# A change to a kernel

A Trainium2 kernel in raw Bass. Each change is traced through the code before it is run; then its result is given, and at the end why.

## The inputs

The reference program's inputs, by name, type and shape:

~~~text
x: float32 [16, 512, 256]
ctx_1024: float32 [16, 1601, 256]
mask_BxS2_bk0: bool [16, 1601]
L0_xattn_Wq: float32 [256, 256]
L0_xattn_Wkv: float32 [256, 512]
L0_xattn_Wp: float32 [256, 256]
L0_xattn_bp: float32 [256]
L0_xattn_ln_g: float32 [16]
L0_xattn_ln_b: float32 [16]
L0_ffn_U1: float32 [256, 64]
L0_ffn_V1: float32 [64, 1024]
L0_ffn_b1: float32 [1024]
L0_ffn_U2: float32 [1024, 64]
L0_ffn_V2: float32 [64, 256]
L0_ffn_b2: float32 [256]
L1_xattn_Wq: float32 [256, 16]
L1_xattn_bq: float32 [16]
L1_xattn_Wk: float32 [256, 16]
L1_xattn_bk: float32 [16]
L1_xattn_Wv: float32 [256, 16]
L1_xattn_bv: float32 [16]
L1_xattn_Wout: float32 [256, 256]
L1_xattn_bout: float32 [256]
L1_ffn_phi: float32 [256, 64, 32]
L1_ffn_W: float32 [64, 256, 256]
L1_ffn_b: float32 [64, 256]
~~~

## The kernel

This version passes the check below. Parts that the changes do not touch are left out, as marked.

~~~python
from contextlib import ExitStack
import concourse.bass as bass
from concourse import mybir
ALU = mybir.AluOpType
ACT = mybir.ActivationFunctionType
AX = mybir.AxisListType
F32 = mybir.dt.float32
BF16 = mybir.dt.bfloat16
I32 = mybir.dt.int32
P = 128
B, S, D = 16, 512, 256
NK = 1601
QT = S // P
# ... lines 14 to 17 left out
G = H // HG
TT = KC + QT
NP = 6 * HD
NR = NP + 3
PW = -(-NK // 4)
RANK, FF = 64, 1024
FC = FF // P
# ... lines 25 to 31 stand in the diff
def transpose_bank_uses():
    order = []
    stack = lambda g: [("stack", g, u) for u in range(10)]
    order += stack(0) + stack(1) + [("max", 0, u) for u in range(2)]
    for g in range(G):
        if g > 0:
            order.append(("out", g - 1, 0))
# ... lines 39 to 46 left out
def layers(nc, x, ctx_in, mask, w, x3_d, xn_d, xnT_d, y_d, out):
    with ExitStack() as keep:
        sbk = lambda name, shape, dt=F32: keep.enter_context(nc.sbuf_tensor(name, shape, dt))
        ident = sbk("ident", [P, P])
        psum = keep.enter_context(nc.psum_tensor("psum", [P, 8, 512], F32))
        stage_one(nc, x, ctx_in, mask, w, x3_d, xn_d, xnT_d, ident, psum)
        stage_two(nc, w, x3_d, xn_d, xnT_d, y_d, out, ident, psum)
# ... lines 54 to 66 left out
def stage_one(nc, x, ctx_d, mask, w, x3_d, xn_d, xnT_d, ident, psum):
    with ExitStack() as st:
        sb = lambda name, shape, dt=F32: st.enter_context(nc.sbuf_tensor(name, shape, dt))
        sem = lambda name: st.enter_context(nc.semaphore(name))
        bank = [psum[:, i, :] for i in range(8)]
        identb = sb("identb", [P, P], BF16)
# ... lines 73 to 115 left out
        xw = sb("xw", [P, QT, D])
        xv = sb("xv", [P, QT, D])
        xn = sb("xn", [P, QT, D])
# ... lines 119 to 206 left out
        stored = sem("stored")
        POOL_STEPS = 2 * G
        NW = 32
        block = st.enter_context(nc.Block())
        @block.sync
        def _(sp):
# ... lines 213 to 262 left out
        def _(pool):
            pool.memset(ident[:, :], 0.0).then_inc(ident_made, 1)
            pool.wait_ge(ident_made, 1)
            pool.affine_select(out=ident[:, :], in_=ident[:, :], compare_op=ALU.not_equal, fill=1.0,
                               base=0, pattern=[[-1, P]], channel_multiplier=1).then_inc(ident_made, 1)
# ... lines 268 to 301 left out
            def tail(b):
                def base(k, dst, src, bias):
# ... lines 304 to 315 left out
        def _(pe):
            mm = nc.tensor.matmul
# ... lines 318 to 394 left out
            tb = bank[6].bitcast(BF16)
# ... lines 396 to 597 left out
        def _(act):
            fn = nc.scalar.activation
# ... lines 600 to 605 left out
            def queries(b):
                act.wait_ge(q_mm, b + 1)
                fn(kraw[:, KC:KC + 4, :].rearrange("p (n a) d -> p n (a d)", n=2), psum[:, 4:6, :],
                   ACT.Copy).then_inc(q_raw, 1)
            def head(b):
                def context(c):
# ... lines 612 to 618 left out
                    fn(kraw[0:m, c, :], src[0:m, 0:D], ACT.Copy).then_inc(kv_raw, 1)
                def norm():
                    act.wait_ge(sq_summed, b * (KC + 1) + KC + 1)
                    fn(rstd[:, :, :], ssq[:, :, :], ACT.Sqrt, bias=eps[:, 0:1], scale=1.0 / HD).then_inc(head_std, 1)
# ... lines 623 to 643 left out
            tb = bank[6].bitcast(BF16)
            def stack_evac(b, g, u):
# ... lines 646 to 652 left out
                fn(dst, tb[0:NP, 0:n], ACT.Copy).then_inc(t_free, 1)
            def max_evac(b, g, u):
                act.wait_ge(t_full, b * USES + USE["max", g, u] + 1)
                fn(qst[g % 3][96:NR, 2 * u:2 * u + 2, :].rearrange("p a q -> p (a q)"), tb[96:NR, 0:2 * S],
                   ACT.Copy).then_inc(t_free, 1)
            def attention(b):
                for g in range(G):
                    for c in range(KC):
                        m = key_rows(c)
                        for i in range(2):
# ... lines 663 to 665 left out
                            fn(probs[0:m, (2 * c + i) % 4, :].rearrange("p (a q) -> p a q", a=2),
                               psum[0:m, 2 * i:2 * i + 2, :], ACT.Exp, scale=float(HD) ** 0.5).then_inc(s_exp, 1)
# ... lines 668 to 676 left out
                    fn(o_sb[:, :], bank[7], ACT.Copy).then_inc(o_copied, 1)
# ... lines 678 to 680 left out
            def tail(b):
                def layer_norm_std(k):
                    act.wait_ge(ln_var, b * 3 + k)
                    fn(std[:, :], mv[:, :, 1], ACT.Sqrt, bias=eps[:, 0:1]).then_inc(ln_std, 1)
                def ffn_rank():
                    act.wait_ge(ffn_mm, b * 2 + 1)
                    fn(pT, bank[2][0:RANK, :], ACT.Copy).then_inc(ffn_act, 1)
                def ffn(f):
                    if f < FC:
                        act.wait_ge(h_mm, b * FC + f + 1)
                        fn(hT[:, f, :], bank[f % 2], ACT.Gelu_apprx_tanh, bias=b1c[:, f:f + 1]).then_inc(h_act, 1)
                def ffn_out():
                    act.wait_ge(ffn_mm, b * 2 + 2)
                    fn(pT, bank[3][0:RANK, :], ACT.Copy).then_inc(ffn_act, 1)
                    layer_norm_std(2)
                def layer_one_queries():
                    act.wait_ge(q1_mm, b + 1)
                    fn(q1T[0:A1, :], bank[2][0:A1, :], ACT.Identity, bias=bq[:, 0:1], scale=1.0 / A1).then_inc(q1_act, 1)
                def score_std():
                    act.wait_ge(sc_var, b + 1)
                    fn(sg[:, :], mv1[:, :, 1], ACT.Sqrt, scale=NK / (NK - 1.0)).then_inc(sc_std, 1)
                def layer_one(c):
# ... lines 703 to 707 left out
                        act.wait_ge(pv1_mm, b * KC + c - 7)
                    fn(probs[0:m, c % 4, (c // 4 % 2) * 512:(c // 4 % 2 + 1) * 512], bank[c % 2][0:m, :],
                       ACT.Exp, bias=maskcol[0:m, c:c + 1]).then_inc(s1_exp, 1)
                def layer_one_out():
                    act.wait_ge(pv1_mm, b * KC + KC)
                    fn(o_sb[:, :], bank[3], ACT.Copy).then_inc(o_copied_1, 1)
# ... lines 714 to 722 stand in the diff
                         "out": layer_one_out, "x3T": store}
                steps.update({("ffn", f): (lambda f=f: ffn(f)) for f in range(FC + 2)})
                steps.update({("s1", c): (lambda c=c: layer_one(c)) for c in range(KC + 2)})
                return steps
            first_norm(0)
            queries(0)
            run_woven(None, head(0))
            attention(0)
            with act.Fori(1, B) as b:
# ... lines 732 to 734 left out
        @block.vector
        def _(dve):
            v = nc.vector
            steps = [0]
            def setup(ins):
                steps[0] += 1
                ins.then_inc(setup_dve, 1)
# ... lines 742 to 757 left out
            for k in range(2):
                for n, wt in ((k, wq[:, k, :]), (2 + k, wkv[:, k, 0:D])):
                    wh = wt.rearrange("p (h d) -> p h d", h=H)
                    setup(v.tensor_reduce(mean_w[:, n, :], wh, AX.X, ALU.add))
                    setup(v.tensor_scalar(mean_w[:, n, :], mean_w[:, n, :], 1.0 / HD, None, ALU.mult))
# ... lines 763 to 777 left out
            v.tensor_scalar(maskb[0:KL, KC - 1, :], bank[0][0:KL, (KC - 1) * B:KC * B],
                            -1e-32, None, ALU.mult).then_inc(setup_dve, 1)
            dve.wait_ge(setup_dve, SETUP_DVE + 1)
            dve.sem_inc(t_free, 1)
            dve.sem_inc(xnT_ready, 1)
            def linker(signal, b, steps):
                count = [0]
                def link(ins):
                    count[0] += 1
                    ins.then_inc(signal, 1)
                    dve.wait_ge(signal, b * steps + count[0])
                return link, count
            def layer_norm(src, dst, stats, moments, root, inverse, var, dev, n, ready, link):
                for t in range(QT):
                    ins = v.bn_stats(stats[:, t, :], src[:, t, :])
                link(ins)
                v.tensor_copy(inverse[:, :], stats[:, :, 0])
                for t in range(QT):
                    ins = v.bn_aggr(moments[:, t, :], stats[:, t, :])
                ins.then_inc(var, 1)
                dve.wait_ge(dev, n)
                link(v.reciprocal(inverse[:, :], root[:, :]))
                for t in range(QT):
                    ins = v.tensor_scalar(dst[:, t, :], src[:, t, :], moments[:, t, 0:1], inverse[:, t:t + 1],
                                          ALU.subtract, ALU.mult)
                ins.then_inc(ready, 1)
            def first_norm(b):
                link, count = linker(first_step, b, FIRST_STEPS)
# ... lines 806 to 810 left out
            def head(b):
                link, count = linker(head_step, b, HEAD_STEPS)
# ... lines 813 to 823 left out
                def square_sum(c):
                    m = key_rows(c)
                    dve.wait_ge(kv_raw, b * KC + c + 1)
                    v.tensor_reduce(ssq[0:m, c, :], sq[0:m, c % 4, :].rearrange("p (h d) -> p h d", h=H),
                                    AX.X, ALU.add).then_inc(sq_summed, 1)
# ... lines 829 to 878 left out
            def minus_maximum(b, g, link):
# ... lines 880 to 886 left out
                v.tensor_tensor(mxp[:, :, 2], mxr[:, :], mxp[:, :, 1], ALU.subtract).then_inc(mx_ready, 1)
            def attention(b):
                link, count = linker(attention_step, b, ATTENTION_STEPS)
                def heads_out(g):
# ... lines 891 to 893 left out
                    for t in range(QT):
                        ins = v.tensor_tensor(
# ... lines 896 to 898 left out
                    ins.then_inc(t_free, 1)
# ... lines 900 to 911 left out
            def tail(b):
                link, count = linker(tail_step, b, TAIL_STEPS)
                def heads_transposed():
                    dve.wait_ge(attn_tr, b + 1)
                    dve.wait_ge(stored, 1 + b * 48)
                    v.tensor_copy(xnT[:, :, :], psum[:, 0:2, :]).then_inc(attnT_ready, 1)
                def residual_and_norm(dst, k):
                    dve.wait_ge(proj_mm, b * 3 + k)
                    dve.wait_ge(x_based, 1 + b * 3 + k)
                    for i in range(2):
                        half = dst[:, 2 * i:2 * i + 2, :].rearrange("p t d -> p (t d)")
                        ins = v.tensor_tensor(half, bank[2 + i], half, ALU.add)
                    ins.then_inc(x_new, 1)
# ... lines 925 to 938 left out
                def scale_queries():
                    dve.wait_ge(sc_stat, b * 16 + 16)
                    v.tensor_copy(rs[:, :], st1[:, :, 0, 0])
                    for t in range(QT):
                        ins = v.bn_aggr(mv1[:, t, :], st1[:, t, :, :].rearrange("p a b -> p (a b)"))
                    ins.then_inc(sc_var, 1)
# ... lines 945 to 950 left out
                    v.scalar_tensor_tensor(out=qa[:, :, 2 * A1], in0=mv1[:, :, 0], scalar=-1.0, in1=rs[:, :],
                                           op0=ALU.mult, op1=ALU.mult).then_inc(qa_ready, 1)
# ... lines 953 to 955 left out
                def layer_one_out():
                    dve.wait_ge(proj_mm, b * 3 + 3)
                    dve.wait_ge(x_based, 1 + b * 3 + 3)
                    for t in range(QT):
                        ins = v.reciprocal(rs[:, t:t + 1], bank[t][:, D:D + 1])
                    link(ins)
                    for t in range(QT):
                        ins = v.scalar_tensor_tensor(out=xw[:, t, :], in0=bank[t][:, 0:D], scalar=rs[:, t:t + 1],
                                                     in1=xw[:, t, :], op0=ALU.mult, op1=ALU.add)
                    ins.then_inc(x_new, 1)
                    dve.wait_ge(x_new, b * 3 + 3)
                    layer_norm(xw, xn, bst, mv, std, rs, ln_var, ln_std, b * 3 + 3, xn_ready, link)
                steps = {"attnT": heads_transposed, "proj": lambda: residual_and_norm(xw, 1),
# ... lines 969 to 972 left out
                return steps, count
            def woven(tail_of, head_of):
# ... lines 975 to 977 left out
                assert tc is None or tc[0] == TAIL_STEPS, tc
                assert hc is None or hc[0] == HEAD_STEPS, hc
# ... lines 980 to 982 left out
            with dve.Fori(1, B) as b:
                woven(b - 1, b)
                attention(b)
            woven(B - 1, None)
SETUP_DVE = 19 + 1 + 12 + 4 + 4 + 1 + 1
FIRST_STEPS = 2
HEAD_STEPS = 1 + 6 + 4
ATTENTION_STEPS = 2 * 3 + 3 * 4 + G
# ... lines 991 to 1277 stand in the diff
        'L1_xattn_Wout', 'L1_xattn_bout', 'L1_ffn_phi', 'L1_ffn_W', 'L1_ffn_b']
def kernel(**inputs):
    import numpy as _np
    import concourse.bacc as _bacc
    from concourse import mybir as _mybir
    from concourse.bass_utils import run_bass_kernel_spmd as _run
    nc = _bacc.Bacc("TRN2", target_bir_lowering=False, num_devices=1)
    arrays, args = {}, {}
    for name in _INS:
# ... lines 1287 to 1290 left out
        args[name] = nc.dram_tensor(f"in_{name}", a.shape, _mybir.dt.from_np(a.dtype), kind="ExternalInput").ap()
    out = nc.dram_tensor("out_0", (B, S, D), F32, kind="ExternalOutput").ap()
    x3_d = nc.dram_tensor("x3_scratch", (B, S, D), F32, kind="Internal").ap()
    xn_d = nc.dram_tensor("xn_scratch", (B, S, D), F32, kind="Internal").ap()
    xnT_d = nc.dram_tensor("xnT_scratch", (B, P, 2, S), F32, kind="Internal").ap()
    y_d = nc.dram_tensor("y_scratch", (B, NS, D), F32, kind="Internal").ap()
    layers(nc, args["x"], args["ctx_1024"], args["mask_BxS2_bk0"], args, x3_d, xn_d, xnT_d, y_d, out)
    r = _run(nc, [arrays], core_ids=[0])
    return r.results[0]["out_0"]
~~~

## The check

Each version is built for the chip and then run in the instruction-level simulator with its race detector on. The run must end, and the outputs must be finite and agree with the reference within bounds. A version can fail by a data race, a semaphore race, a deadlock, NaN or inf, wrong values, a read of memory that it has not written, or a refusal by the build. The simulator fills memory that was never written with NaN and refuses most reads of bytes that still belong to an earlier tile. The race detector takes semaphore waits and drains, with what follows from them, as order. Queue order serves between TensorE's matmuls and transposes, except in the row-tile case below; on another engine it does not order a compute instruction's write after an earlier compute instruction's read, whatever the distance. It also counts as data races, when nothing orders them, two engines on one PSUM bank and 32-partition quadrant, reads included; two matmuls from different row tiles of one tiling mode into one bank and quadrant; and two Pool instructions in which different Q7 cores both read or both write the same 16 partitions, the cores being counted from each operand's start partition. A wait on an engine's compute instruction covers its earlier compute instructions. Most reads of SBUF or PSUM bytes last written under another tensor's name are refused, padding included.

## Change 1, to the kernel above

~~~diff
--- before.py
+++ after.py
@@ -25,7 +25,6 @@
 A1 = 16
 NS, SP_, NE = 2048, 32, 64
 R1 = 65
-SC = 256
 EPS = 1e-5
 def key_rows(c):
     return P if c < KC - 1 else KL
@@ -714,9 +713,9 @@
                     layer_norm_std(3)
                 def store():
                     act.wait_ge(x_new, b * 3 + 3)
-                    act.dma_start(x3_d[b].rearrange("(t p) d -> p t d", p=P), xw[:, :, :]).then_inc(stored, 16)
+                    act.dma_start(x3_d[b].rearrange("(p t) d -> p t d", t=QT), xw[:, :, :]).then_inc(stored, 16)
                     act.wait_ge(xn_ready, b * 3 + 3)
-                    act.dma_start(xn_d[b].rearrange("(t p) d -> p t d", p=P), xn[:, :, :]).then_inc(stored, 16)
+                    act.dma_start(xn_d[b].rearrange("(p t) d -> p t d", t=QT), xn[:, :, :]).then_inc(stored, 16)
                     act.wait_ge(xnT_ready, 1 + b * 3 + 3)
                     act.dma_start(xnT_d[b], xnT[:, :, :]).then_inc(stored, 16)
                 steps = {"proj": lambda: layer_norm_std(1), "u1": ffn_rank, "v2": ffn_out, "q1": layer_one_queries, "qtr": score_std,
@@ -991,287 +990,389 @@
 TAIL_STEPS = 3 * 2 + 1 + 2 + 1
 def stage_two(nc, w, x3_d, xn_d, xnT_d, y_d, out, ident, psum):
     phi_d = w["L1_ffn_phi"].rearrange("(k p) n q -> p k (n q)", p=P)
-    NC = NS // SC
+    SL = P
+    NSL = NS // SL
+    EN = SL // SP_
+    RING = 10
+    AHEAD = RING - QT
+    PAIRS = B // 2
+    TILES = NSL * QT
+    LAG = 2
     with ExitStack() as st:
         sb = lambda name, shape, dt=F32: st.enter_context(nc.sbuf_tensor(name, shape, dt))
         sem = lambda name: st.enter_context(nc.semaphore(name))
         bank = [psum[:, i, :] for i in range(8)]
-        negs = sb("negs", [P, B, QT])
-        onesr = sb("onesr", [1, P])
         xT = sb("xT", [P, B, 2, S])
-        NT = B * NC
-        with ExitStack() as s2:
-            sb2 = lambda name, shape, dt=F32: s2.enter_context(nc.sbuf_tensor(name, shape, dt))
-            sem2 = lambda name: s2.enter_context(nc.semaphore(name))
-            disp = sb2("disp", [P, QT, B, SC])
-            phi = sb2("phi", [P, 2, SC])
-            we = sb2("we", [P, SC // SP_, 2, D])
-            be = sb2("be", [P, 2, D])
-            bm = sb2("bm", [P, SC])
-            bsum = sb2("bsum", [P, SC])
-            mxs = sb2("mxs", [P, B])
-            xnb = sb2("xnb", [P, 2, QT, D])
-            slT = sb2("slT", [P, 2, 2, SC])
-            ysb = sb2("ysb", [P, 2, 2, D])
-            x_in = sem2("x_in2")
-            par_in = sem2("par_in")
-            l_mm = sem2("l_mm")
-            l_copied = sem2("l_copied")
-            first = sem2("first")
-            shifted = sem2("shifted")
-            exped = sem2("exped")
-            summed = sem2("summed")
-            normed = sem2("normed")
-            dstep = sem2("dstep")
-            xn_in = [sem2(f"xn_in{i}") for i in range(2)]
-            sl_mm = sem2("sl_mm")
-            sl_copied = sem2("sl_copied")
-            y_mm = sem2("y_mm")
-            y_ready = sem2("y_ready")
-            y_stored = [sem2(f"y_stored{i}") for i in range(2)]
-            block = s2.enter_context(nc.Block())
-            EN = SC // SP_
-            @block.sync
-            def _(sp):
-                for b4 in range(4):
-                    sp.dma_start(xT[:, 4 * b4:4 * b4 + 4, :, :],
-                                 xnT_d[4 * b4:4 * b4 + 4].rearrange("b p k s -> p b k s")).then_inc(x_in, 16)
-                with sp.Fori(0, NC) as s:
-                    sp.wait_ge(y_ready, 1 + s * B)
-                    sp.dma_start(phi[:, :, :], phi_d[:, :, bass.ds(s * SC, SC)]).then_inc(par_in, 16)
-                    sp.dma_start(we[:, :, :, :], w["L1_ffn_W"][bass.ds(s * EN, EN)].rearrange(
-                        "n (k p) e -> p n k e", p=P)).then_inc(par_in, 16)
-                    for i in range(EN):
-                        sp.dma_start(be[32 * (i % 4):32 * (i % 4) + 32, i // 4, :],
-                                     w["L1_ffn_b"][bass.ds(s * EN + i, 1), :].broadcast_to((SP_, D)))\
-                            .then_inc(par_in, 16)
-                    for b in range(B):
-                        if b >= 2:
-                            sp.wait_ge(sl_mm, 1 + s * B + b - 1)
-                        sp.dma_start(xnb[:, b % 2, :, :], xn_d[b].rearrange("(t p) d -> p t d", p=P))\
-                            .then_inc(xn_in[b % 2], 16)
-            @block.gpsimd
-            def _(pool):
-                with pool.Fori(0, NC) as s:
-                    for t in range(QT):
-                        pool.wait_ge(summed, s * QT + t + 1)
-                        pool.tensor_tensor(disp[:, t, :, :], disp[:, t, :, :],
-                                           bsum[:, None, :].broadcast_to((P, B, SC)), ALU.mult).then_inc(normed, 1)
-            @block.tensor
-            def _(pe):
-                mm = nc.tensor.matmul
-                pe.wait_ge(x_in, 64)
-                pe.sem_inc(sl_mm, 1)
-                with pe.Fori(0, NC) as s:
-                    pe.wait_ge(par_in, (s + 1) * 16 * (2 + EN))
-                    for t in range(QT):
-                        for bb in range(B // 2):
-                            n = t * B // 2 + bb
-                            if n >= 4:
-                                pe.wait_ge(l_copied, s * QT * B // 2 + n - 3)
-                            for a in range(2):
-                                for k in range(2):
-                                    last = mm(bank[n % 4][:, a * SC:(a + 1) * SC],
-                                              xT[:, 2 * bb + a, k, t * P:(t + 1) * P], phi[:, k, :],
-                                              start=(k == 0), stop=(k == 1))
-                            last.then_inc(l_mm, 1)
-                    pe.wait_ge(normed, s * QT + QT)
-                    def slots(b):
-                        pe.wait_ge(xn_in[b % 2], (s * (B // 2) + b // 2 + 1) * 16)
-                        if b >= 1:
-                            pe.wait_ge(sl_copied, s * B + b)
-                        for h in range(2):
-                            for t in range(QT):
-                                last = mm(bank[4 + h][:, 0:SC], xnb[:, b % 2, t, h * P:(h + 1) * P],
-                                          disp[:, t, b, :], start=(t == 0), stop=(t == QT - 1))
-                        last.then_inc(sl_mm, 1)
-                    def experts(b):
-                        pe.wait_ge(sl_copied, s * B + b + 1)
-                        if b >= 1:
-                            pe.wait_ge(y_ready, 1 + s * B + b)
-                        for a in range(SC // P):
-                            for k in range(2):
-                                for j in range(4):
-                                    c0 = a * P + 32 * j
-                                    last = mm(bank[6 + a][32 * j:32 * j + 32, 0:D], slT[:, b % 2, k, c0:c0 + 32],
-                                              we[:, 4 * a + j, k, :], start=(k == 0), stop=(k == 1),
-                                              skip_group_check=True)
-                        last.then_inc(y_mm, 1)
-                    slots(0)
-                    for b in range(B):
-                        if b + 1 < B:
-                            slots(b + 1)
-                        experts(b)
-            @block.scalar
-            def _(act):
-                fn = nc.scalar.activation
-                for i in range(2):
-                    act.sem_inc(y_stored[i], 1)
-                with act.Fori(0, NC) as s:
-                    def store_y(b):
-                        act.wait_ge(y_ready, 1 + s * B + b + 1)
-                        act.dma_start(y_d[b, bass.ds(s * SC, SC), :].rearrange("(a p) e -> p a e", p=P),
-                                      ysb[:, b % 2, :, :]).then_inc(y_stored[b % 2], 16)
-                    act.wait_ge(sl_mm, 1 + s * B)
-                    for t in range(QT):
-                        for bb in range(B // 2):
-                            n = t * B // 2 + bb
-                            act.wait_ge(l_mm, s * QT * B // 2 + n + 1)
-                            fn(disp[:, t, 2 * bb:2 * bb + 2, :].rearrange("p a n -> p (a n)"), bank[n % 4],
-                               ACT.Copy).then_inc(l_copied, 1)
-                        if t >= 1:
-                            act.wait_ge(shifted, s * QT + t)
-                            fn(disp[:, t - 1, :, :], disp[:, t - 1, :, :], ACT.Exp).then_inc(exped, 1)
-                    act.wait_ge(shifted, s * QT + QT)
-                    fn(disp[:, QT - 1, :, :], disp[:, QT - 1, :, :], ACT.Exp).then_inc(exped, 1)
-                    for b in range(B):
-                        act.wait_ge(sl_mm, 1 + s * B + b + 1)
-                        if b >= 2:
-                            act.wait_ge(y_mm, s * B + b - 1)
-                        for h in range(2):
-                            e = fn(slT[:, b % 2, h, :], bank[4 + h][:, 0:SC], ACT.Copy)
-                        e.then_inc(sl_copied, 1)
-                        if b >= 1:
-                            store_y(b - 1)
-                    store_y(B - 1)
-                for i in range(2):
-                    act.wait_ge(y_stored[i], 1 + 16 * NT // 2)
-            @block.vector
-            def _(dve):
-                v = nc.vector
-                v.memset(onesr[:, :], 1.0)
-                v.memset(negs[:, :, :], -3.0e38).then_inc(first, 1)
-                dve.wait_ge(first, 1)
-                dve.sem_inc(y_ready, 1)
-                PER = QT * 3
-                with dve.Fori(0, NC) as s:
-                    count = [0]
-                    def link(ins):
-                        count[0] += 1
-                        ins.then_inc(dstep, 1)
-                        dve.wait_ge(dstep, s * PER + count[0])
-                    def shift(t):
-                        dve.wait_ge(l_copied, s * QT * B // 2 + (t + 1) * B // 2)
-                        v.tensor_reduce(mxs[:, :], disp[:, t, :, :], AX.X, ALU.max)
-                        link(v.tensor_reduce(bm[:, :], disp[:, t, :, :].rearrange("p b n -> p n b"), AX.X, ALU.max))
-                        v.tensor_tensor(disp[:, t, :, :], disp[:, t, :, :],
-                                        bm[:, None, :].broadcast_to((P, B, SC)), ALU.subtract).then_inc(shifted, 1)
-                        link(v.tensor_tensor(negs[:, :, t], negs[:, :, t], mxs[:, :], ALU.max))
-                    def total(t):
-                        dve.wait_ge(exped, s * QT + t + 1)
-                        if t >= 1:
-                            dve.wait_ge(normed, s * QT + t)
-                        link(v.tensor_reduce(bsum[:, :], disp[:, t, :, :].rearrange("p b n -> p n b"), AX.X, ALU.add))
-                        v.reciprocal(bsum[:, :], bsum[:, :]).then_inc(summed, 1)
-                    shift(0)
-                    for t in range(QT):
-                        if t + 1 < QT:
-                            shift(t + 1)
-                        total(t)
-                    for b in range(B):
-                        dve.wait_ge(y_mm, s * B + b + 1)
-                        dve.wait_ge(y_stored[b % 2], 1 + (s * (B // 2) + b // 2) * 16)
-                        for a in range(2):
-                            ins = v.tensor_tensor(ysb[:, b % 2, a, :], bank[6 + a][:, 0:D], be[:, a, :], ALU.add)
-                        ins.then_inc(y_ready, 1)
-                    assert count[0] == PER
-        with ExitStack() as s3:
-            sb3 = lambda name, shape, dt=F32: s3.enter_context(nc.sbuf_tensor(name, shape, dt))
-            sem3 = lambda name: s3.enter_context(nc.semaphore(name))
-            KS = NS // P
-            phi = sb3("phi_all", [P, 2, NS])
-            ya = sb3("ya", [P, KS, D + 1])
-            x3 = sb3("x3", [P, QT, D])
-            xc = sb3("xc", [P, 2, S])
-            ng = sb3("ng", [P, QT])
-            ngr = sb3("ngr", [1, S])
-            ex = sb3("ex", [P, 3, S])
-            rc = sb3("rc", [P, QT])
-            par = sem3("par3")
-            y_in = sem3("y_in")
-            x_in = sem3("x_in3")
-            made = sem3("made3")
-            n_ready = sem3("n_ready")
-            n_tr = sem3("n_tr")
-            nr_ready = sem3("nr_ready")
-            c_mm = sem3("c_mm")
-            c_exp = sem3("c_exp")
-            o_mm = sem3("o_mm")
-            o_rc = sem3("o_rc")
-            o_ready = sem3("o_ready")
-            o_stored = sem3("o_stored")
-            block = s3.enter_context(nc.Block())
-            @block.sync
-            def _(sp):
-                sp.dma_start(phi[:, :, :], phi_d).then_inc(par, 16)
-                sp.sem_inc(o_stored, 1)
-                with sp.Fori(0, B) as b:
-                    sp.wait_ge(o_mm, 1 + b * KS)
-                    sp.dma_start(ya[:, :, 0:D], y_d[b].rearrange("(c p) e -> p c e", p=P)).then_inc(y_in, 16)
-                    sp.wait_ge(o_stored, 1 + b * 16)
-                    sp.dma_start(x3[:, :, :], x3_d[b].rearrange("(t p) d -> p t d", p=P)).then_inc(x_in, 16)
-                    sp.wait_ge(o_ready, 1 + b + 1)
-                    sp.dma_start(out[b].rearrange("(t p) d -> p t d", p=P), x3[:, :, :]).then_inc(o_stored, 16)
-                sp.wait_ge(o_stored, 1 + 16 * B)
-            @block.tensor
-            def _(pe):
-                mm = nc.tensor.matmul
-                pe.wait_ge(par, 16)
-                pe.wait_ge(made, 1)
-                pe.sem_inc(o_mm, 1)
-                with pe.Fori(0, B) as b:
-                    pe.wait_ge(n_ready, b + 1)
-                    for t in range(QT):
-                        last = nc.tensor.transpose(bank[0][0:1, t * P:(t + 1) * P], ng[:, t:t + 1], ident[:, :])
-                    last.then_inc(n_tr, 1)
-                    pe.wait_ge(nr_ready, b + 1)
-                    for c in range(KS + 2):
-                        if c < KS:
-                            if c >= 4:
-                                pe.wait_ge(c_exp, b * KS + c - 3)
-                            o = bank[c % 4]
-                            for k in range(2):
-                                mm(o, phi[:, k, c * P:(c + 1) * P], xc[:, k, :], start=(k == 0), stop=False)
-                            mm(o, onesr[:, :], ngr[:, :], start=False, stop=True).then_inc(c_mm, 1)
-                        if c >= 2:
-                            e = c - 2
-                            if e == 0:
-                                pe.wait_ge(y_in, b * 16 + 16)
-                                pe.wait_ge(o_ready, 1 + b)
-                            pe.wait_ge(c_exp, b * KS + e + 1)
-                            for t in range(QT):
-                                last = mm(bank[4 + t][:, 0:D + 1], ex[:, e % 3, t * P:(t + 1) * P], ya[:, e, :],
-                                          start=(e == 0), stop=(e == KS - 1))
-                            last.then_inc(o_mm, 1)
-            @block.scalar
-            def _(act):
-                with act.Fori(0, B) as b:
-                    for c in range(KS):
-                        act.wait_ge(c_mm, b * KS + c + 1)
-                        if c >= 3:
-                            act.wait_ge(o_mm, 1 + b * KS + c - 2)
-                        nc.scalar.activation(ex[:, c % 3, :], bank[c % 4], ACT.Exp).then_inc(c_exp, 1)
-            @block.vector
-            def _(dve):
-                v = nc.vector
-                v.memset(ya[:, :, D:D + 1], 1.0).then_inc(made, 1)
-                dve.sem_inc(o_ready, 1)
-                with dve.Fori(0, B) as b:
-                    v.tensor_scalar(ng[:, :, None], negs[:, bass.ds(b, 1), :].rearrange("p a t -> p t a"), -1.0, None,
-                                    ALU.mult).then_inc(n_ready, 1)
-                    v.tensor_copy(xc[:, :, :], xT[:, bass.ds(b, 1), :, :].rearrange("p a k s -> p (a k) s"))
-                    dve.wait_ge(n_tr, b + 1)
-                    v.tensor_copy(ngr[:, :], bank[0][0:1, :]).then_inc(nr_ready, 1)
-                    dve.wait_ge(o_mm, 1 + b * KS + KS)
-                    dve.wait_ge(x_in, b * 16 + 16)
-                    for t in range(QT):
-                        ins = v.reciprocal(rc[:, t:t + 1], bank[4 + t][:, D:D + 1])
-                    ins.then_inc(o_rc, 1)
-                    dve.wait_ge(o_rc, b + 1)
-                    for t in range(QT):
-                        ins = v.scalar_tensor_tensor(out=x3[:, t, :], in0=bank[4 + t][:, 0:D], scalar=rc[:, t:t + 1],
-                                                     in1=x3[:, t, :], op0=ALU.mult, op1=ALU.add)
-                    ins.then_inc(o_ready, 1)
+        phi = sb("phi", [P, 2, NS])
+        disp = sb("disp", [P, RING, B, SL])
+        we = sb("we", [P, 2, EN, 2, D])
+        be = sb("be", [P, 2, D])
+        xnb = sb("xnb", [P, 2, QT, D])
+        slT = sb("slT", [P, 2, 2, 2, SL])
+        ysb = sb("ysb", [P, 2, 2, D])
+        mtree = sb("mtree", [P, PAIRS, SL])
+        stree = sb("stree", [P, PAIRS, SL])
+        bm = sb("bm", [P, SL])
+        rz = sb("rz", [P, 2, SL])
+        mxs = sb("mxs", [P, B])
+        negs = sb("negs", [P, QT, B])
+        ngr = sb("ngr", [P, QT, B])
+        ngp = sb("ngp", [P, QT, B, 3], BF16)
+        ones3 = sb("ones3", [P, P], BF16)
+        identb = sb("identb2", [P, P], BF16)
+        flat = disp[:, :, :, :].rearrange("p r b n -> p (r b n)")
+        TILE = B * SL
+        ya = [flat[:, 4 * TILE:4 * TILE + NSL * (D + 1)].rearrange("p (c e) -> p c e", e=D + 1),
+              flat[:, 4 * TILE + NSL * (D + 1):4 * TILE + 2 * NSL * (D + 1)].rearrange("p (c e) -> p c e", e=D + 1)]
+        x3 = [flat[:, 9 * TILE + i * QT * D:9 * TILE + (i + 1) * QT * D].rearrange("p (t d) -> p t d", d=D)
+              for i in range(2)]
+        ex = [flat[:, i * S:(i + 1) * S] for i in range(4)]
+        shift = [flat[:, TILE + i * 256:TILE + (i + 1) * 256].bitcast(BF16) for i in range(2)]
+        rc = sb("rc", [P, 2, QT])
+        x_in = sem("x_in2")
+        phi_in = sem("phi_in")
+        par_in = [sem(f"par_in{i}") for i in range(2)]
+        xn_in = [sem(f"xn_in{i}") for i in range(2)]
+        made = sem("made2")
+        l_mm = sem("l_mm")
+        l_copied = sem("l_copied")
+        front_step = sem("front_step")
+        back_step = sem("back_step")
+        shifted = sem("shifted")
+        exped = sem("exped")
+        summed = sem("summed")
+        normed = sem("normed")
+        sl_mm = sem("sl_mm")
+        sl_copied = sem("sl_copied")
+        y_mm = sem("y_mm")
+        y_ready = sem("y_ready")
+        y_stored = [sem(f"y_stored{i}") for i in range(2)]
+        ng_step = sem("ng_step")
+        ng_ready = sem("ng_ready")
+        ng_tr = sem("ng_tr")
+        shift_zero = sem("shift_zero")
+        shift_ready = sem("shift_ready")
+        ones_made = sem("ones_made")
+        y_in = [sem(f"y_in{i}") for i in range(2)]
+        x3_in = [sem(f"x3_in{i}") for i in range(2)]
+        c_mm = sem("c_mm")
+        c_exp = sem("c_exp")
+        o_mm = sem("o_mm")
+        o_rc = sem("o_rc")
+        o_ready = sem("o_ready")
+        o_stored = [sem(f"o_stored{i}") for i in range(2)]
+        block = st.enter_context(nc.Block())
+        @block.sync
+        def _(sp):
+            sp.dma_start(phi[:, :, :], phi_d).then_inc(phi_in, 16)
+            for b4 in range(4):
+                sp.dma_start(xT[:, 4 * b4:4 * b4 + 4, :, :],
+                             xnT_d[4 * b4:4 * b4 + 4].rearrange("b p k s -> p b k s")).then_inc(x_in, 16)
+            def parameters(s):
+                if s >= 2:
+                    sp.wait_ge(y_ready, PAIRS * (s - 1))
+                sp.dma_start(we[:, s % 2, :, :, :], w["L1_ffn_W"][s * EN:(s + 1) * EN].rearrange(
+                    "n (k p) e -> p n k e", p=P)).then_inc(par_in[s % 2], 16)
+                for i in range(EN):
+                    sp.dma_start(be[32 * i:32 * i + 32, s % 2, :],
+                                 w["L1_ffn_b"][s * EN + i:s * EN + i + 1, :].broadcast_to((SP_, D)))\
+                        .then_inc(par_in[s % 2], 16)
+            parameters(0)
+            for s in range(NSL):
+                for b in range(B):
+                    n = s * B + b
+                    if n >= 2:
+                        sp.wait_ge(sl_mm, n - 1)
+                    sp.dma_start(xnb[:, b % 2, :, :], xn_d[b].rearrange("(p t) d -> p t d", t=QT))\
+                        .then_inc(xn_in[b % 2], 16)
+                    if b == 6 and s + 1 < NSL:
+                        parameters(s + 1)
+            def values(b, c0, c1):
+                sp.dma_start(ya[b % 2][:, c0:c1, 0:D],
+                             y_d[b].rearrange("(p c) e -> p c e", c=NSL)[:, c0:c1, :]).then_inc(y_in[b % 2], 16)
+            def residual(b):
+                sp.dma_start(x3[b % 2], x3_d[b].rearrange("(p t) d -> p t d", t=QT)).then_inc(x3_in[b % 2], 16)
+            sp.wait_ge(ones_made, 1)
+            for i in range(2):
+                sp.wait_ge(y_stored[i], 16 * PAIRS * NSL // 2)
+            for b in range(B):
+                if b >= 2:
+                    sp.wait_ge(o_mm, NSL * (b - 1))
+                values(b, 0, NSL)
+                if b >= 2:
+                    sp.wait_ge(o_stored[b % 2], 16 * (b // 2))
+                residual(b)
+            for i in range(2):
+                sp.wait_ge(o_stored[i], 16 * (B // 2))
+        @block.gpsimd
+        def _(pool):
+            pool.memset(ones3[:, :], 0.0).then_inc(made, 1)
+            pool.wait_ge(made, 1)
+            pool.memset(ones3[0:3, :], 1.0).then_inc(made, 1)
+            pool.tensor_copy(identb[:, :], ident[:, :]).then_inc(made, 1)
+            def normalise(n):
+                d = disp[:, n % RING, :, :]
+                pool.wait_ge(summed, n + 1)
+                pool.tensor_tensor(d, d, rz[:, n % 2, None, :].broadcast_to((P, B, SL)),
+                                   ALU.mult).then_inc(normed, 1)
+            for n in range(TILES):
+                normalise(n)
+        @block.tensor
+        def _(pe):
+            mm = nc.tensor.matmul
+            pe.wait_ge(phi_in, 16)
+            pe.wait_ge(x_in, 64)
+            def logits(n, q):
+                u = 4 * n + q
+                s, t = n // QT, n % QT
+                if u >= 4:
+                    pe.wait_ge(l_copied, u - 3)
+                for a in range(4):
+                    for k in range(2):
+                        last = mm(bank[u % 4][:, a * SL:(a + 1) * SL], xT[:, 4 * q + a, k, t * P:(t + 1) * P],
+                                  phi[:, k, s * SL:(s + 1) * SL], start=(k == 0), stop=(k == 1))
+                last.then_inc(l_mm, 1)
+            def slots(s, p):
+                n = s * PAIRS + p
+                if p == 0:
+                    pe.wait_ge(normed, QT * (s + 1))
+                if n >= 2:
+                    pe.wait_ge(sl_copied, n - 1)
+                for a in range(2):
+                    b = 2 * p + a
+                    pe.wait_ge(xn_in[a], 16 * (n + 1))
+                    for h in range(2):
+                        for t in range(QT):
+                            last = mm(bank[4 + n % 2][:, (2 * a + h) * SL:(2 * a + h + 1) * SL],
+                                      xnb[:, a, t, h * P:(h + 1) * P], disp[:, (QT * s + t) % RING, b, :],
+                                      start=(t == 0), stop=(t == QT - 1))
+                    last.then_inc(sl_mm, 1)
+            def experts(s, p):
+                n = s * PAIRS + p
+                if p == 0:
+                    pe.wait_ge(par_in[s % 2], 16 * (1 + EN) * (s // 2 + 1))
+                pe.wait_ge(sl_copied, n + 1)
+                if n >= 2:
+                    pe.wait_ge(y_ready, n - 1)
+                for a in range(2):
+                    for k in range(2):
+                        for j in range(EN):
+                            last = mm(bank[6 + n % 2][32 * j:32 * j + 32, a * D:(a + 1) * D],
+                                      slT[:, n % 2, a, k, 32 * j:32 * j + 32], we[:, s % 2, j, k, :],
+                                      start=(k == 0), stop=(k == 1), skip_group_check=True)
+                last.then_inc(y_mm, 1)
+            for n in range(AHEAD):
+                for q in range(4):
+                    logits(n, q)
+            for g in range(NSL * PAIRS):
+                s, p = g // PAIRS, g % PAIRS
+                n = AHEAD + g // 2
+                if n < TILES:
+                    logits(n, 2 * (g % 2))
+                slots(s, p)
+                if n < TILES:
+                    logits(n, 2 * (g % 2) + 1)
+                if g >= 1:
+                    experts((g - 1) // PAIRS, (g - 1) % PAIRS)
+            experts(NSL - 1, PAIRS - 1)
+            def shift_rows(b):
+                if b == 0:
+                    pe.wait_ge(ng_ready, 1)
+                    pe.wait_ge(made, 3)
+                tb = bank[3 - b % 2].bitcast(BF16)
+                for t in range(QT):
+                    last = nc.tensor.transpose(tb[0:3, t * P:(t + 1) * P], ngp[:, t, b, :], identb[:, :])
+                last.then_inc(ng_tr, 1)
+            def scores(b, c):
+                n = b * NSL + c
+                if n >= 2:
+                    pe.wait_ge(c_exp, n - 1)
+                o = bank[n % 2]
+                for k in range(2):
+                    mm(o, phi[:, k, c * P:(c + 1) * P], xT[:, b, k, :], start=(k == 0), stop=False)
+                if c == 0:
+                    pe.wait_ge(shift_ready, b + 1)
+                mm(o, ones3[:, :], shift[b % 2], start=False, stop=True).then_inc(c_mm, 1)
+            def combine(b, e):
+                n = b * NSL + e
+                if e == 0:
+                    pe.wait_ge(y_in[b % 2], 16 * (b // 2 + 1))
+                    if b >= 1:
+                        pe.wait_ge(o_ready, b)
+                pe.wait_ge(c_exp, n + 1)
+                for t in range(QT):
+                    last = mm(bank[4 + t][:, 0:D + 1], ex[n % 4][:, t * P:(t + 1) * P], ya[b % 2][:, e, :],
+                              start=(e == 0), stop=(e == NSL - 1))
+                last.then_inc(o_mm, 1)
+            pe.wait_ge(y_ready, PAIRS * NSL)
+            shift_rows(0)
+            for n in range(B * NSL + LAG):
+                b, c = n // NSL, n % NSL
+                if n < B * NSL:
+                    if c == NSL // 2 and b + 1 < B:
+                        shift_rows(b + 1)
+                    scores(b, c)
+                if n >= LAG:
+                    combine((n - LAG) // NSL, (n - LAG) % NSL)
+        @block.scalar
+        def _(act):
+            fn = nc.scalar.activation
+            def evacuate(n, q):
+                u = 4 * n + q
+                if q == 0 and n >= RING:
+                    act.wait_ge(sl_mm, B * ((n - RING) // QT + 1))
+                act.wait_ge(l_mm, u + 1)
+                fn(disp[:, n % RING, 4 * q:4 * q + 4, :].rearrange("p a n -> p (a n)"), bank[u % 4],
+                   ACT.Copy).then_inc(l_copied, 1)
+            def exponent(n):
+                act.wait_ge(shifted, n + 1)
+                d = disp[:, n % RING, :, :].rearrange("p b n -> p (b n)")
+                fn(d, d, ACT.Exp).then_inc(exped, 1)
+            def slots_out(g):
+                act.wait_ge(sl_mm, 2 * g + 2)
+                if g >= 2:
+                    act.wait_ge(y_mm, g - 1)
+                fn(slT[:, g % 2, :, :, :].rearrange("p a h n -> p (a h n)"), bank[4 + g % 2],
+                   ACT.Copy).then_inc(sl_copied, 1)
+            def store_y(g):
+                s, p = g // PAIRS, g % PAIRS
+                act.wait_ge(y_ready, g + 1)
+                act.dma_start(y_d[2 * p:2 * p + 2].rearrange("b (q c) e -> q c b e", c=NSL)[:, s, :, :],
+                              ysb[:, g % 2, :, :]).then_inc(y_stored[g % 2], 16)
+            for n in range(AHEAD):
+                for q in range(4):
+                    evacuate(n, q)
+                if n >= 1:
+                    exponent(n - 1)
+            exponent(AHEAD - 1)
+            for g in range(NSL * PAIRS):
+                n = AHEAD + g // 2
+                if n < TILES:
+                    evacuate(n, 2 * (g % 2))
+                slots_out(g)
+                if n < TILES:
+                    evacuate(n, 2 * (g % 2) + 1)
+                if g % 2 == 1 and AHEAD <= n - 1 < TILES:
+                    exponent(n - 1)
+                if g >= 2:
+                    store_y(g - 2)
+                if n == TILES and g % 2 == 0:
+                    exponent(n - 1)
+            store_y(NSL * PAIRS - 2)
+            store_y(NSL * PAIRS - 1)
+            for n in range(B * NSL):
+                act.wait_ge(c_mm, n + 1)
+                if n == 0:
+                    act.wait_ge(sl_mm, B * NSL)
+                if n >= 4:
+                    act.wait_ge(o_mm, n - 3)
+                fn(ex[n % 4], bank[n % 2], ACT.Exp).then_inc(c_exp, 1)
+                b, c = n // NSL, n % NSL
+                if b >= 1 and c == 6:
+                    act.wait_ge(o_ready, b)
+                    act.dma_start(out[b - 1].rearrange("(t p) d -> p t d", p=P), x3[(b - 1) % 2])\
+                        .then_inc(o_stored[(b - 1) % 2], 16)
+            act.wait_ge(o_ready, B)
+            act.dma_start(out[B - 1].rearrange("(t p) d -> p t d", p=P), x3[(B - 1) % 2])\
+                .then_inc(o_stored[(B - 1) % 2], 16)
+        @block.vector
+        def _(dve):
+            v = nc.vector
+            v.memset(negs[:, :, :], -3.0e38).then_inc(made, 1)
+            def front(n):
+                dve.wait_ge(l_copied, 4 * n + 4)
+                d = disp[:, n % RING, :, :]
+                base = 5 * n
+                v.tensor_tensor(mtree[:, :, :], d[:, 0:8, :], d[:, 8:16, :], ALU.max).then_inc(front_step, 1)
+                v.tensor_reduce(mxs[:, :], d, AX.X, ALU.max).then_inc(front_step, 1)
+                dve.wait_ge(front_step, base + 1)
+                v.tensor_tensor(mtree[:, 0:4, :], mtree[:, 0:4, :], mtree[:, 4:8, :], ALU.max).then_inc(front_step, 1)
+                dve.wait_ge(front_step, base + 3)
+                v.tensor_tensor(mtree[:, 0:2, :], mtree[:, 0:2, :], mtree[:, 2:4, :], ALU.max).then_inc(front_step, 1)
+                dve.wait_ge(front_step, base + 4)
+                v.tensor_tensor(bm[:, :], mtree[:, 0, :], mtree[:, 1, :], ALU.max).then_inc(front_step, 1)
+                dve.wait_ge(front_step, base + 5)
+                v.tensor_tensor(d, d, bm[:, None, :].broadcast_to((P, B, SL)), ALU.subtract).then_inc(shifted, 1)
+                if n == 0:
+                    dve.wait_ge(made, 4)
+                v.tensor_tensor(negs[:, n % QT, :], negs[:, n % QT, :], mxs[:, :], ALU.max).then_inc(ng_step, 1)
+            def back(n):
+                dve.wait_ge(exped, n + 1)
+                d = disp[:, n % RING, :, :]
+                base = 4 * n
+                v.tensor_tensor(stree[:, :, :], d[:, 0:8, :], d[:, 8:16, :], ALU.add).then_inc(back_step, 1)
+                dve.wait_ge(back_step, base + 1)
+                v.tensor_tensor(stree[:, 0:4, :], stree[:, 0:4, :], stree[:, 4:8, :], ALU.add).then_inc(back_step, 1)
+                dve.wait_ge(back_step, base + 2)
+                v.tensor_tensor(stree[:, 0:2, :], stree[:, 0:2, :], stree[:, 2:4, :], ALU.add).then_inc(back_step, 1)
+                dve.wait_ge(back_step, base + 3)
+                if n >= 2:
+                    dve.wait_ge(normed, n - 1)
+                v.tensor_tensor(rz[:, n % 2, :], stree[:, 0, :], stree[:, 1, :], ALU.add).then_inc(back_step, 1)
+                dve.wait_ge(back_step, base + 4)
+                v.reciprocal(rz[:, n % 2, :], rz[:, n % 2, :]).then_inc(summed, 1)
+            def add_bias(g):
+                s = g // PAIRS
+                dve.wait_ge(y_mm, g + 1)
+                if g >= 2:
+                    dve.wait_ge(y_stored[g % 2], 16 * (g // 2))
+                v.tensor_tensor(ysb[:, g % 2, :, :], bank[6 + g % 2].rearrange("p (a e) -> p a e", e=D),
+                                be[:, s % 2, None, :].broadcast_to((P, 2, D)), ALU.add).then_inc(y_ready, 1)
+            for n in range(AHEAD):
+                front(n)
+                if n >= 1:
+                    back(n - 1)
+            back(AHEAD - 1)
+            for g in range(NSL * PAIRS):
+                n = AHEAD + g // 2
+                if g >= 2:
+                    add_bias(g - 2)
+                if g % 2 == 0 and AHEAD <= n - 1 < TILES:
+                    front(n - 1)
+                if g % 2 == 1 and AHEAD <= n - 2 < TILES:
+                    back(n - 2)
+                if g % 2 == 1 and n - 1 == TILES - 1 and n >= TILES:
+                    back(n - 1)
+            add_bias(NSL * PAIRS - 2)
+            add_bias(NSL * PAIRS - 1)
+            dve.wait_ge(ng_step, TILES)
+            v.tensor_scalar(ngp[:, :, :, 0], negs[:, :, :], -1.0, None, ALU.mult).then_inc(ng_step, 1)
+            dve.wait_ge(ng_step, TILES + 1)
+            v.scalar_tensor_tensor(out=ngr[:, :, :], in0=negs[:, :, :], scalar=-1.0, in1=ngp[:, :, :, 0],
+                                   op0=ALU.mult, op1=ALU.subtract).then_inc(ng_step, 1)
+            dve.wait_ge(ng_step, TILES + 2)
+            v.tensor_copy(ngp[:, :, :, 1], ngr[:, :, :]).then_inc(ng_step, 1)
+            dve.wait_ge(ng_step, TILES + 3)
+            v.tensor_tensor(ngp[:, :, :, 2], ngr[:, :, :], ngp[:, :, :, 1], ALU.subtract).then_inc(ng_ready, 1)
+            dve.wait_ge(sl_mm, B * NSL)
+            for i in range(2):
+                v.memset(ya[i][:, :, D:D + 1], 1.0)
+            for i in range(2):
+                ins = v.memset(shift[i], 0.0)
+            ins.then_inc(ones_made, 1)
+            dve.wait_ge(ones_made, 1)
+            def shift_rows(b):
+                dve.wait_ge(ng_tr, b + 1)
+                if b >= 2:
+                    dve.wait_ge(c_mm, NSL * (b - 1))
+                v.tensor_copy(shift[b % 2][0:3, :], bank[3 - b % 2].bitcast(BF16)[0:3, 0:S]).then_inc(shift_ready, 1)
+            def finish(b):
+                dve.wait_ge(o_mm, NSL * (b + 1))
+                for t in range(QT):
+                    ins = v.reciprocal(rc[:, b % 2, t:t + 1], bank[4 + t][:, D:D + 1])
+                ins.then_inc(o_rc, 1)
+                dve.wait_ge(o_rc, b + 1)
+                dve.wait_ge(x3_in[b % 2], 16 * (b // 2 + 1))
+                for t in range(QT):
+                    ins = v.scalar_tensor_tensor(out=x3[b % 2][:, t, :], in0=bank[4 + t][:, 0:D],
+                                                 scalar=rc[:, b % 2, t:t + 1], in1=x3[b % 2][:, t, :],
+                                                 op0=ALU.mult, op1=ALU.add)
+                ins.then_inc(o_ready, 1)
+            shift_rows(0)
+            for b in range(B):
+                if b + 1 < B:
+                    shift_rows(b + 1)
+                finish(b)
 _INS = ['x', 'ctx_1024', 'mask_BxS2_bk0', 'L0_xattn_Wq', 'L0_xattn_Wkv', 'L0_xattn_Wp', 'L0_xattn_bp',
         'L0_xattn_ln_g', 'L0_xattn_ln_b', 'L0_ffn_U1', 'L0_ffn_V1', 'L0_ffn_b1', 'L0_ffn_U2', 'L0_ffn_V2',
         'L0_ffn_b2', 'L1_xattn_Wq', 'L1_xattn_bq', 'L1_xattn_Wk', 'L1_xattn_bk', 'L1_xattn_Wv', 'L1_xattn_bv',
~~~

### Trace

1. Hunks in order.
   - Hunk 1 drops `SC`.
   - Hunk 2 changes the row layout of the DRAM stores of `xw` and `xn` to `(p t)`. It touches `x3_d`, `xn_d` and `stored`.
   - Hunk 3 replaces stage two with one block. It has a ten-tile `disp` ring, and views `ya`, `x3`, `ex` and `shift` carved from that ring. `ones3`, `identb` and `ngp` are BF16. Banks 0-3 hold logits, 4-5 slots and 6-7 experts; later 0-1 hold scores, 2-3 shift transposes and 4-7 combine. It adds about forty semaphores, with `made` incremented by both Pool and DVE.

2. Do the DRAM layouts agree? `xw[p,t]` holds token t*128+p and goes to row 4p+t of `x3_d`. `residual` and the `xnb` load use the same `(p t)` form, so each buffer comes back as it was. The final store uses `(t p)`, which restores true token order. For `y_d`, slot s*128+q goes to row 16q+s, and `values` puts row 16p+c at `ya[p,c]`, which is slot c*128+p. That matches `phi[:, k, c * P:(c + 1) * P]`. The layouts close.

3. Space, in bytes per partition: `xT` 65536, `phi` 16384, `disp` 81920, `we` 16384, `be` 2048, `xnb` 8192, `slT` 4096, `ysb` 4096, `mtree` 4096, `stree` 4096. These sum to 206848. The small ones are `bm` 512, `rz` 1024, `mxs` 64, `negs` 256, `ngr` 256, `ngp` 384, `ones3` 256, `identb` 256, `rc` 32 and the kept `ident` 512, or 3552 together. The total is 210400 against about 212,800 usable (the Trainium skill's SBUF page gives roughly 208 KiB). It fits by about 2,400 bytes.

4. Ring views, in fp32 elements with TILE = 2048. `ex` covers 0-2047 and `shift` 2048-2559. The two `ya` cover 8192-16415, and `x3` covers 18432-20479. None overlap and the end equals 10*2048. All belong to `disp`, so no foreign name is read. The first overwrites follow `dve.wait_ge(sl_mm, B * NSL)`, `sp.wait_ge(ones_made, 1)` or ACT's wait for `sl_mm` 256, and the last slot matmuls came after `normed` 64. That closes.

5. Semaphore `made`, trip by trip. Pool issues `pool.memset(ones3[:, :], 0.0).then_inc(made, 1)`, then `pool.wait_ge(made, 1)`, then the memset of rows 0:3 to 1.0. DVE's first instruction in the same block is `v.memset(negs[:, :, :], -3.0e38).then_inc(made, 1)`. Can the DVE increment meet Pool's wait? No DVE wait stands before that memset, and both engines start when the block starts. `negs` has 64 fp32 elements per partition and `ones3` has 128 bf16 elements, so DVE can well finish first. The value 1 then means "negs filled" rather than "ones3 zeroed". The wait at 1 can be met by either of two unordered increments. The guarded step is a second write of `ones3[0:3]`, and the wait was placed there to hold it behind the first. This is a semaphore race on every schedule, since nothing orders the two increments.

6. Do the other waits on `made` suffer too? `front(0)` waits for 4, which is the full sum of three Pool increments and one DVE increment, so it is unambiguous. PE's `pe.wait_ge(made, 3)` stands behind `ng_ready` 1, which follows that wait for 4. Both are sound, and only Pool's wait for 1 is open.

7. DVE scratch reuse. `front(n)` writes `mxs` with `tensor_reduce`, and its last instruction reads it: `v.tensor_tensor(negs..., mxs[:, :], ALU.max).then_inc(ng_step, 1)`. The prologue runs front(0), front(1), back(0), front(2). Before front(1)'s reduce only `dve.wait_ge(l_copied, 8)` stands. ACT's copies do not depend on front(0)'s final `ng_step` instruction, and `exponent(0)` waits only for `shifted` 1, which precedes it. So front(1) writes `mxs` after front(0)'s read with queue order alone, and the check does not take that as order. This is a data race, later in time. For n = 2 the waits inside back(0) cover the read in front(1).

8. Other DVE chains. `mtree` is freed by `front_step` base+5. `stree` is freed by base+4. `rz[n%2]` is rewritten after `normed` n-1, which covers tile n-2. These close.

9. Ring reuse. `evacuate(10, 0)` waits for `sl_mm` 16, the end of slab 0, whose tiles are 0-3. `evacuate(14, 0)` waits for 32, which covers tile 4. That is sufficient. On PE, `logits(6, 0)` has u = 24 and waits for `l_copied` 21, which frees bank 0.

10. PSUM. Slots group g writes bank 4+g%2 after `sl_copied` g-1. Experts start the a=1 group only after both k of a=0 are done, so clearing the bank's bits harms no open sum. Transposes into bank 3 come after `ng_ready`, whose chain includes `l_copied` 256. Combine takes banks 4-7 after `sl_copied` 128 and `y_ready` 128. The first scores are likewise covered.

11. The shift split. The three BF16 parts are the rounded negative maximum, its rounded residue and the rest. `ones3` is zero outside rows 0-2 and `shift` is zeroed before use, so the 128-row matmul reads no NaN. Transposes and matmuls pair BF16 with BF16. Rewriting `shift[b % 2]` waits for `c_mm` 16(b-1), which ends batch b-2.

12. Weighing. Layouts, space, ring and banks hold, and no build refusal or circular wait appears. Two ordering faults remain. The two-source `made` is met at the very start of stage two, when Pool reaches its wait. The `mxs` write after read is met only once tile 1's logits are copied. Both are certain from the text, and the first comes earlier. The forecast is a semaphore race on `made`, with a data race on `mxs` as the lesser alternative.

Verdict before the run: it fails with a semaphore race (chance of passing: 4 in 100).

### Result

The version failed with a semaphore race.

~~~text
SemaphoreRace: Pool (I-9869) waits for semaphore $174 made2 >= 1, which can be met by Pool (I-9867) (incremented it to 1) and also by DVE (I-21618) (incremented it to 2): on hardware the wait may pass after either.
~~~

## Trying a fix

Step 5 found it: Pool I-9869 waits for `made2` >= 1, which Pool I-9867 (the `ones3` zeroing) or DVE I-21618 (the `negs` memset) can meet. The memset needs its own semaphore; the unused `shift_zero` supplies one. Step 7's `mxs` overwrite needs an `ng_step` wait.

~~~diff
--- before.py
+++ after.py
@@ -1051,5 +1051,5 @@
         ng_ready = sem("ng_ready")
         ng_tr = sem("ng_tr")
-        shift_zero = sem("shift_zero")
+        negs_made = sem("negs_made")
         shift_ready = sem("shift_ready")
         ones_made = sem("ones_made")
@@ -1257,6 +1257,4 @@
                 if g >= 2:
                     store_y(g - 2)
-                if n == TILES and g % 2 == 0:
-                    exponent(n - 1)
             store_y(NSL * PAIRS - 2)
             store_y(NSL * PAIRS - 1)
@@ -1279,5 +1277,5 @@
         def _(dve):
             v = nc.vector
-            v.memset(negs[:, :, :], -3.0e38).then_inc(made, 1)
+            v.memset(negs[:, :, :], -3.0e38).then_inc(negs_made, 1)
             def front(n):
                 dve.wait_ge(l_copied, 4 * n + 4)
@@ -1285,4 +1283,6 @@
                 base = 5 * n
                 v.tensor_tensor(mtree[:, :, :], d[:, 0:8, :], d[:, 8:16, :], ALU.max).then_inc(front_step, 1)
+                if n >= 1:
+                    dve.wait_ge(ng_step, n)
                 v.tensor_reduce(mxs[:, :], d, AX.X, ALU.max).then_inc(front_step, 1)
                 dve.wait_ge(front_step, base + 1)
@@ -1295,5 +1295,5 @@
                 v.tensor_tensor(d, d, bm[:, None, :].broadcast_to((P, B, SL)), ALU.subtract).then_inc(shifted, 1)
                 if n == 0:
-                    dve.wait_ge(made, 4)
+                    dve.wait_ge(negs_made, 1)
                 v.tensor_tensor(negs[:, n % QT, :], negs[:, n % QT, :], mxs[:, :], ALU.max).then_inc(ng_step, 1)
             def back(n):
@@ -1332,6 +1332,4 @@
                 if g % 2 == 1 and AHEAD <= n - 2 < TILES:
                     back(n - 2)
-                if g % 2 == 1 and n - 1 == TILES - 1 and n >= TILES:
-                    back(n - 1)
             add_bias(NSL * PAIRS - 2)
             add_bias(NSL * PAIRS - 1)
~~~

Only Pool now increments `made`, and `ng_step` n orders each `mxs` write after its last read. The two deleted branches ran tile 63 twice: `exponent(63)` at g = 116 and 117, `back(63)` at g = 117 and 119. The single calls left, at 117 and 119, still precede the slots at g = 120 that need `normed` 64. The semaphore count is unchanged. A hidden ordering fault in the long second stage remains the main risk. Chance of passing: 79 in 100.

The patched version passed the check.

The run confirms that the patch passes the check; it was not run on a chip. It cures the race on `made`: Pool's wait for 1 now has one source. The new `ng_step` wait is redundant where waits inside `back` already cover the read. No run tested that wait, or the removal of the second `exponent(63)` and `back(63)`, alone. No further place to mend shows in the printed lines.

## Why change 1 failed

The rule that decides is the one the message states: a wait that either of two unordered increments can meet is a semaphore race. Before the change the `negs` memset had its own semaphore, `first`, and `made3` was incremented by DVE alone, so a value of 1 had one meaning in each.

On a chip an early pass would probably do no damage here. Both memsets start at partition 0, so rows 0 to 2 belong to the same Q7 core in each. The Trainium skill's GPSIMD page says a core starts its next instruction once its share of the previous one is done. The PE wait for 3 came behind `ng_ready`, hence behind the full 4. Not run on a chip.

The trace in hindsight. Step 5 decided it. Step 8 is false: "`rz[n%2]` is rewritten after `normed` n-1 ... These close". `back(63)` is called at g=117 and again at g=119; the repeat rewrites `rz[:, 1]` after `normed` 62 only, with its `back_step` waits already met. Step 12 is false: "Two ordering faults remain". ACT also calls `exponent(63)` at g=116 and g=117, exponentiating tile 63 twice. The patched version drops both repeats. Step 7's `mxs` race was real by the stated rules and is absent there, through `dve.wait_ge(ng_step, n)`; no run shows it failing.

To carry over. When a new block has two engines increment one semaphore, test every wait below the full sum for which increments can meet it. Where a software pipeline has special end cases, list the calls for the last tile and check that each stage runs once.
